# A change to a kernel

A Trainium2 kernel in Tile. Each change is traced through the code before it is run; then its result is given, and at the end why.

## The kernel

This version passes the check below. Parts that the changes do not touch are left out, as marked.

~~~python
from contextlib import ExitStack, nullcontext
import concourse.bass as bass
import concourse.tile as tile
from concourse import bass_isa, mybir
from concourse._compat import with_exitstack
from concourse.masks import make_identity
F32 = mybir.dt.float32
F32R = mybir.dt.float32r
BF16 = mybir.dt.bfloat16
U8 = mybir.dt.uint8
AF = mybir.ActivationFunctionType
ALU = mybir.AluOpType
AX = mybir.AxisListType
PSUM = bass.MemoryType.PSUM
P = 128
BN_EPS = 1e-6
LN_EPS = 1e-5
NEG_BIG = -9000000000000000.0
TINY = 1e-30
(G_ENC, B_ENC, MB_ENC, MG_ENC, MBETA_ENC, MB_DEC, MG_DEC, MBETA_DEC, Q_B, K_B) = range(10)
NPRM = 10
@with_exitstack
# ... lines 23 to 47 left out
):
    nc = tc.nc
    N, F = x.shape
    H = w0.shape[1]
    C = F // P
    NT = (N + P - 1) // P
    NFULL = N // P
    BLOCKS = [(i * P, min(P, N - i * P)) for i in range(NT)]
    BANK = 512
    Q = 32
    REST = N - NFULL * P
    assert 0 < REST <= Q and C * Q == P
    const = ctx.enter_context(tc.tile_pool(name="const", bufs=1))
    big = ctx.enter_context(tc.tile_pool(name="big", bufs=1))
    small = ctx.enter_context(tc.tile_pool(name="small", bufs=4))
    ident = const.tile([P, P], F32, name="ident")
    make_identity(nc, ident)
    prm_sb = const.tile([P, NPRM, C], F32, name="prm_sb")
    rdeg = const.tile([P, NT], F32, name="rdeg")
    ones = const.tile([P, P], F32, name="ones")
    nc.vector.memset(ones, 1.0)
    quarters = const.tile([P, C, Q], F32, name="quarters")
# ... lines 70 to 78 left out
    def rows_tile(name):
        return big.tile([P, NT, F], F32, tag="rows", name=name)
    def load_weight(pool, w, name):
        t = pool.tile([P, C, F], F32, tag=name, name=name)
        nc.sync.dma_start(t, w.rearrange("(c p) o -> p c o", p=P))
        return t
    def load_row(pool, v, name):
        t = pool.tile([P, F], F32, tag=name, name=name)
        nc.sync.dma_start(t, v.partition_broadcast(P))
        return t
    def inv_std(dst, var, eps):
        nc.vector.tensor_scalar(dst, var, eps, None, ALU.add)
        nc.scalar.activation(dst, dst, AF.Sqrt)
        nc.vector.reciprocal(dst, dst)
    def row_stats(y, n):
        st = small.tile([P, 6], F32, tag="ln_st", name="ln_st")
        nc.vector.bn_stats(st[:n], y)
        mv = small.tile([P, 2], F32, tag="ln_mv", name="ln_mv")
        nc.vector.bn_aggr(mv[:n], st[:n])
        rstd = small.tile([P, 1], F32, tag="ln_rstd", name="ln_rstd")
        inv_std(rstd[:n], mv[:n, 1:2], LN_EPS)
        return mv[:n, 0:1], rstd[:n]
    def layer_norm(dst, y, n):
        mean, rstd = row_stats(y, n)
        nc.vector.tensor_scalar(dst, y, mean, rstd, ALU.subtract, ALU.mult)
    def project_rows(ps, xt, w, n):
        for c in range(C):
            nc.tensor.matmul(ps[:n], xt[:, c, :n], w[:, c, :], start=(c == 0), stop=(c == C - 1))
    NHALF, HB, HP = 2, 3, 2
    HW = 2 * ((N + 3) // 4)
    assert HW <= HB * BANK and NT * P - N < P and NT % 2 == 0
    HSPAN = [(k * HW, min(HW, N - k * HW)) for k in range(NHALF)]
    BW = 2 * ((HW + 2 * HB - 1) // (2 * HB))
    HCH = [[(q * BW, min(BW, w - q * BW)) for q in range(HB)] for _, w in HSPAN]
    CHUNKS = [(h0 + q0, w) for (h0, _), ch in zip(HSPAN, HCH) for q0, w in ch]
    NCH = len(CHUNKS)
    PIECES = [(0, P), (P, CHUNKS[0][1] - P)] + CHUNKS[1:]
    SQ = 4
    SW = 2 * ((HW + 2 * SQ - 1) // (2 * SQ))
    SCH = [[(q * SW, min(SW, w - q * SW)) for q in range(SQ)] for _, w in HSPAN]
    BIG, GUARD = 1.0e30, 1.0 + 2.0**-21
    ORDER = list(range(NT // 2)) + [NT - 1] + list(range(NT // 2, NT - 1))
    ALONE, LAST = 3, 2
    assert ORDER.index(NT - 1) % 2 == ALONE % 2 == NT % 2 + 1
    KEPT = [(8, 11, 14, 18), (1, 4, 7, 9, 11, 14, 17, 20)]
    KEPT = [[ORDER[k] for k in places] for places in KEPT]
    zeros = const.tile([P, NT, NHALF], F32, name="zeros")
    nc.vector.memset(zeros, 0.0)
    dram = ctx.enter_context(tc.tile_pool(name="dram", bufs=1, space=bass.MemoryType.DRAM))
    adj_d = dram.tile([N, N], F32, name="adj_d")
    mqk_d = dram.tile([C, P, C, P], F32, name="mqk_d")
    wqT_d = dram.tile([P, C, P], F32, name="wqT_d")
    wkT_d = dram.tile([P, C, F], F32, name="wkT_d")
    qscale = float(1.0 / F**0.5)
    uq = const.tile([P, C], F32, name="uq")
    feats = ExitStack()
    pf = feats.enter_context(tc.tile_pool(name="feat", bufs=1, side="right"))
    with ExitStack() as l0:
        p0 = l0.enter_context(tc.tile_pool(name="l0", bufs=1))
        kept_d = {
            (hf, p, jt): dram.tile([P, HP, HW], F32, name=f"kept_{hf}_{p}_{jt}")
# ... lines 140 to 144 left out
        f1_d = dram.tile([H, N], F32, name="f1_d")
        SR = SQ * SW // 17
        assert SR <= P and SR * 17 == SQ * SW
        sum_d = dram.tile([H, NHALF, SQ, SW], F32, name="sum_d")
        rs_d = dram.tile([H, NHALF, SQ, SW], F32, name="rs_d")
        def feat_tile(name):
            return pf.tile([P, C, N], F32, tag="feat", name=name)
        ones32 = p0.tile([P, 32], F32, name="ones32")
        nc.vector.memset(ones32, 1.0)
        f2h = p0.tile([P, NT, H], F32, name="f2h")
        nc.vector.memset(f2h[:, NT - 1, :], 0.0)
        HR = (HB - 1) * Q + REST
        def copies(rows):
            for r in range(1, HB):
                nc.gpsimd.dma_start(rows[r * Q : r * Q + REST], rows[:REST])
        bm1 = p0.tile([P, C], F32, name="bm1")
        w0T_sb = p0.tile([P, H, P], F32, name="w0T_sb")
        xw = rows_tile("xw")
        xT_sb = feat_tile("xT_sb")
        def load_mlp(w, name):
            t = pf.tile([P, C, F], F32, tag="mlp_w", name=name)
            nc.sync.dma_start(t, w.rearrange("(c p) o -> p c o", p=P))
            return t
        def project(att, psum):
            held = pf.tile([P, C, F], F32, tag="mlp_w", name="held").rearrange("p c f -> p (c f)")
            w0x = held[:, : H * (P + 2)].rearrange("p (h e) -> p h e", h=H)
            v12 = att.tile([P, H, 2], F32, tag="v12", name="v12", bufs=1)
# ... lines 172 to 175 left out
            for ci, (c0, w) in enumerate(CHUNKS):
# ... lines 177 to 182 left out
                if HB <= ci and len(blocks) < 2:
                    j0 = P * len(blocks)
                    a = att.tile([P, HW], F32, tag="a", name="a", bufs=4)
# ... lines 186 to 188 left out
            pv = psum.tile([P, H, 2], F32, tag="psm0", name="pv")
# ... lines 190 to 196 left out
            stage, *f1b = [
                att.tile([P, HW], F32, tag="f1b", name=name, bufs=HP + 1)
                for name in ["f1_rows"] + ["f1b"] * HP
            ]
            def f1_rows(ci, dst):
                c0, w = CHUNKS[ci]
                pf = psum.tile([P, BANK], F32, tag=f"psm{ci % 2}", name="pf")
                for h in range(H):
                    nc.tensor.matmul(
                        pf[32 * h : 32 * h + 32, :w],
                        wv1[:, h, :],
                        xT_sb[:, h, c0 : c0 + w],
                        start=True,
                        stop=True,
                    )
                nc.vector.tensor_copy(dst[:, :w], pf[:, :w])
# ... lines 213 to 220 left out
            def values_of(jt):
                j0, n = BLOCKS[jt]
                pxw = psum.tile([P, H // HP, BANK], F32, tag=f"po{jt % HB}", name="pxw")
# ... lines 224 to 244 left out
            AT_ONCE = NT - 5
            for jt in range(AT_ONCE):
                values_of(jt)
            def rest(step):
                with tc.issue_after(step.ins):
                    for jt in range(AT_ONCE, NT):
                        values_of(jt)
                    for ci in range(HB, NCH):
                        c0, w = CHUNKS[ci]
                        f1c = att.tile([P, BW], F32, tag="rs", name="f1c")
                        f1_rows(ci, f1c)
                        nc.gpsimd.dma_start(f1_d[:, c0 : c0 + w], f1c[0 : 32 * H : 32, :w])
                    copies(xw[:, NT - 1, :])
                    copies(f2h[:, NT - 1, :])
                    nc.vector.tensor_scalar(bm1, prm_sb[:, MB_DEC, :], 1.0, None, ALU.subtract)
            return f1b, blocks, spread, rest
        def spread_sums(att, hf, p):
            w = HSPAN[hf][1]
            t = att.tile([P, HP, HW], F32, tag="rb", name="rb", bufs=1)
# ... lines 264 to 275 left out
        def attention_pass(values, first, att, psum, finish, f1b=None, blocks=(), spread=None, rest=None, taken={}):
            def count(hf, jt, att, a=None):
                h0, w = HSPAN[hf]
                j0, n = BLOCKS[jt]
                if a is None:
                    a = att.tile([P, HW], F32, tag="a", name="a", bufs=3)
                    nc.sync.dma_start(a[:n, :w], adj_d[j0 : j0 + n, h0 : h0 + w])
                z = att.tile([P, HW], U8, tag="z", name="z", bufs=1)
# ... lines 284 to 292 left out
            def form(hf, p, jt, att, prepare, f1b, tv):
# ... lines 294 to 298 left out
                else:
                    a = att.tile([P, HW], F32, tag="a", name="a", bufs=4 if first else 3)
# ... lines 301 to 316 left out
                if prepare:
                    z = att.tile([P, HW], F32, tag="z", name="z", bufs=1)
# ... lines 319 to 346 left out
            def sum_tiles():
                return [
                    psum.tile([P, BANK], F32, tag=f"psm{k}", name="psm", bufs=1) for k in range(HP)
                ]
# ... lines 351 to 354 left out
            for hf, (h0, w) in enumerate(HSPAN):
                for p in range(H // HP):
                    prepare = first and p == 0
                    if f1b is None or not prepare or hf > 0:
# ... lines 359 to 362 left out
                        if first:
                            f1b = [
                                att.tile([P, HW], F32, tag="f1b", name="f1b", bufs=HP + 1)
# ... lines 366 to 370 left out
                        else:
                            both = att.tile([P, HP, HW], F32, tag="f1b", name="f1b", bufs=2)
# ... lines 373 to 380 left out
                    for place, jt in enumerate(ORDER):
# ... lines 382 to 384 left out
                        t = att.tile([P, HP, HW], F32, tag="t", name="t", bufs=4)
# ... lines 386 to 404 left out
                        if po is None:
                            both = [
                                psum.tile([P, HP, BANK], F32, tag=f"po{q}", name="po", bufs=1)
# ... lines 408 to 434 left out
                        else:
                            whole, m = [], P
                            for k, tag in enumerate(("z", "pair")):
                                both = att.tile([P, HW], F32, tag=tag, name="pair", bufs=1)
# ... lines 439 to 457 left out
        def elu(pool, ps, w, bias=None, less=-1.0, dst=None, last=False):
            r = pool.tile([P, BW], F32, tag="elu_r", name="elu_r", bufs=4)[:, :w]
            m = pool.tile([P, BW], F32, tag="elu_m", name="elu_m", bufs=2)[:, :w]
# ... lines 461 to 464 left out
            if last:
                ready = small.tile([P, 1], F32, tag="ready", name="ready")
# ... lines 467 to 471 left out
        def stats_tile(name, k):
            return p0.tile([P, C, k, 6], F32, tag=name, name=name)
        def batch_scale(stats, gamma, name, more=0):
            mv = pf.tile([P, C, 2], F32, name=f"{name}_mv")
            for c in range(C):
                k = stats.shape[2] - (more if c + 1 < C else 0)
                nc.vector.bn_aggr(mv[:, c, :], stats[:, c, :k].rearrange("p k s -> p (k s)"))
            scale = pf.tile([P, C], F32, name=f"{name}_scale")
            inv_std(scale, mv[:, :, 1], BN_EPS)
            nc.vector.tensor_tensor(scale, scale, prm_sb[:, gamma, :], ALU.mult)
            return scale, mv[:, :, 0]
        ready = [None]
        def batch_shift(scale, mean, beta, name):
            shift = pf.tile([P, C], F32, name=f"{name}_shift")
            nc.vector.tensor_tensor(shift, mean, scale, ALU.mult)
            ready[0] = nc.vector.tensor_tensor(shift, prm_sb[:, beta, :], shift, ALU.subtract)
            return shift
# ... lines 489 to 504 left out
        bias = p0.tile([P, 2, C], F32, name="enc_bias")
        with (
            tc.tile_pool(name="att_a", bufs=2) as att,
            tc.tile_pool(name="ps_a", bufs=1, space=PSUM) as psum,
        ):
# ... lines 510 to 513 left out
            def keep(hf, p, po, sums):
# ... lines 515 to 524 left out
                sm = [att.tile([P, BW], F32, tag="rs", name="sm") for _ in range(HP)]
                if not final:
# ... lines 527 to 533 left out
                    few = att.tile([SR, HP, 17], F32, tag="few", name="few", bufs=1)
# ... lines 535 to 540 left out
                    def scaled(k, r, counted):
                        h = HP * p + k
                        q0, qw = SCH[hf][r]
                        dst = ft[:, h, h0 + q0 : h0 + q0 + qw]
                        if not counted:
                            nc.vector.tensor_tensor(dst, dst, rb[:, k, q0 : q0 + qw], ALU.mult)
                        else:
                            nc.vector.bn_stats(stats[:, h, SQ * hf + r, :], dst)
# ... lines 549 to 554 left out
                sel = att.tile([P, HW], F32, tag="a", name="sel", bufs=4)
# ... lines 556 to 560 left out
                for k in range(HP):
# ... lines 562 to 565 left out
                    for r, (q0, qw) in enumerate(SCH[hf]):
                        pb = psum.tile(
# ... lines 568 to 587 left out
            for name, w in (("wq", wq), ("wk", wk)):
                for part in range(2):
                    tag = "z" if len(raws) == 3 else "a"
                    t = att.tile([P, HW], F32, tag=tag, name=name, bufs=1 if tag == "z" else 4)
# ... lines 592 to 599 left out
            for k, wt in enumerate((wqT, wkT)):
                for o in range(C):
                    slot = o % 2
                    tp = psum.tile([P, BANK], F32, tag=f"psm{slot}", name="tp_w", bufs=1)
# ... lines 604 to 611 left out
        with (
            tc.tile_pool(name="att_c", bufs=1) as att,
            tc.tile_pool(name="ps_c", bufs=1, space=PSUM) as psum,
        ):
            mqk = emb[:, NT - 3 * C : NT - 2 * C, :]
            def merged(c):
                ps = psum.tile([P, F], F32, tag="misc", name="ps_m", bufs=2)
                for o in range(C):
                    nc.tensor.matmul(
                        ps,
                        wqT[:, o, c * P : (c + 1) * P],
                        wkT[:, o, :],
                        start=(o == 0),
                        stop=(o == C - 1),
                    )
                nc.scalar.activation(mqk[:, c, :], ps, AF.Copy, scale=qscale)
# ... lines 628 to 630 left out
            pm = small_product(
                psum.tile([P, F], F32, tag="misc", name="ps_shift", bufs=2),
# ... lines 633 to 656 left out
            pu = small_product(
                psum.tile([P, F], F32, tag="misc", name="ps_u", bufs=2),
# ... lines 659 to 664 left out
            for ci, (c0, w) in enumerate(CHUNKS):
                pss = []
                for o in range(C):
                    if o % HP == 0:
                        slot = (C * ci + o) // HP % HB
                        pair = psum.tile([P, HP, BANK], F32, tag=f"po{slot}", name="ps_mlp")
# ... lines 671 to 689 left out
                while turned < NT and sum(BLOCKS[turned]) <= c0 + w:
                    j0, n = BLOCKS[turned]
                    tp = psum.tile([P, C, P], F32, tag="misc", name="tp_emb", bufs=2)
# ... lines 693 to 726 left out
            def load_x(x_held, ci):
                c0, w = PIECES[ci]
                nc.sync.dma_start(
                    x_held[ci], xT[:, c0 : c0 + w].rearrange("(c p) j -> p c j", p=P)
                )
            def decode(hf, p, po, rb):
                h0, w = HSPAN[hf]
                if p == 0:
                    linked = att.tile([P, HW], BF16, tag="linked", name="linked")
# ... lines 736 to 743 left out
                def take(k, q):
                    h = HP * p + k
                    q0, qw = HCH[hf][q]
                    nc.vector.scalar_tensor_tensor(
                        t[:, h, q0 : q0 + qw],
                        po[HB * k + q][:, :qw],
                        scale2[:, h : h + 1],
                        rb[:, k, q0 : q0 + qw],
                        ALU.mult,
                        ALU.mult,
                    )
                def shifted(k, q):
                    h = HP * p + k
                    q0, qw = HCH[hf][q]
                    y = t[:, h, q0 : q0 + qw]
                    nc.vector.scalar_tensor_tensor(
                        y, y, shift2[:, h : h + 1], linked[:, q0 : q0 + qw], ALU.add, ALU.mult
                    )
                def turn(k, q):
                    h = HP * p + k
                    q0, qw = HCH[hf][q]
                    y = t[:, h, q0 : q0 + qw]
                    ps = po[HB * k + q]
                    if not final:
                        ps = psum.tile([P, BANK], F32, tag="misc", name="ps_y", bufs=2)
                    nc.tensor.matmul(ps[:, :qw], w0T_sb[:, h, :], y, start=True, stop=True)
                    elu(att, ps[:, :qw], qw, dst=y)
                def mlp(q, o, st, wide, part=None):
# ... lines 772 to 776 left out
                    ps = psum.tile([P, BANK], F32, tag="misc", name="ps_dec", bufs=2)
# ... lines 778 to 786 left out
                    if wide:
                        if o == 0:
                            st["r"] = att.tile([P, HP, HW], F32, tag="t", name="r_dec", bufs=4)
# ... lines 790 to 801 left out
                    def add(dst, y, r, o, nth):
                        nc.vector.tensor_tensor(dst, y, r, ALU.add)
                        nc.vector.bn_stats(stats[:, o, nth, :], dst)
# ... lines 805 to 816 left out
                def after(k, q):
                    shifted(k, q)
                    turn(k, q)
# ... lines 820 to 832 left out
                def begin(q):
                    for k in range(HP):
                        take(k, q)
                    for k in range(HP):
                        shifted(k, q)
                def turns(q):
                    for k in range(HP):
                        turn(k, q)
# ... lines 841 to 863 left out
                rest = [
                    att.tile([P, HP, HW], F32, tag="t", name=name, bufs=4).rearrange(
# ... lines 866 to 872 left out
                w1_sb = pf.tile([P, C, F], F32, tag="mlp_w", name="w1_sb")
# ... lines 874 to 893 left out
        dsum = small.tile([P, NT], F32, tag="dsum", name="dsum")
# ... lines 895 to 900 left out
    with (
        tc.tile_pool(name="l1", bufs=1) as p1,
        tc.tile_pool(name="l1ps", bufs=2, space=PSUM) as psum,
        ExitStack() as main,
    ):
        hid_hi = p1.tile([P, NT, F], F32R, name="hid_hi")
        hid_lo = p1.tile([P, NT, F], F32R, name="hid_lo")
        nc.gpsimd.memset(hid_hi[:, NT - 1, :].bitcast(F32), 0.0)
        work = main.enter_context(tc.tile_pool(name="l1w", bufs=2))
        with tc.tile_pool(name="l1a", bufs=1) as pre:
# ... lines 911 to 914 left out
            for ci, (c0, w) in enumerate(PIECES):
# ... lines 916 to 925 left out
                while turned < NT and sum(BLOCKS[turned]) <= c0 + w:
                    it = turned
                    i0, n = BLOCKS[it]
                    tp = psum.tile([P, C, P], F32, tag="po0", name="tp_out")
                    for c in range(C):
                        nc.tensor.transpose(tp[:n, c, :], ot[:, c, i0 : i0 + n], ident)
                    ps = psum.tile([P, F], F32, tag="po1", name="ps_hid")
# ... lines 933 to 935 left out
                    less = small.tile([P, 1], F32, tag="less", name="less")
                    nc.vector.tensor_scalar(less[:n], mean, rstd, -1.0, ALU.mult, ALU.mult)
                    nc.scalar.activation(xs[:n, it, :], rows, AF.Identity, bias=less[:n], scale=rstd)
                    full = pre.tile([P, F], F32, tag="full", name="full")
# ... lines 940 to 953 left out
        pw2 = l2_weights.enter_context(tc.tile_pool(name="l2wt", bufs=1, side="right"))
        G = 4
        later = []
        for g in range(0, NT, G):
# ... lines 958 to 965 left out
            pos = {
                it: psum.tile([P, F], F32, tag=f"po{it - g}", name="ps_nb", bufs=1 + (it - g < 2))
                for it in group
            }
            for jt, (j0, m) in enumerate(BLOCKS):
# ... lines 971 to 973 left out
                raw = work.tile([P, G * P], F32, tag="raw", name="raw", bufs=5)
                a = work.tile([P, G * P], F32R, tag="at", name="at", bufs=3)
# ... lines 976 to 1003 left out
    featp = ctx.enter_context(tc.tile_pool(name="featp", bufs=1))
    GROUP = 2
    HF = F // 2
    assert NT % GROUP == 0 and NFULL == NT - 1 and HF == 2 * P
    GROUPS = [[g, g + 1] for g in range(0, NT, GROUP)]
    NG = len(GROUPS)
    REMNANT = NG - 1
    GSPAN = [(g[0] * P, sum(BLOCKS[it][1] for it in g)) for g in GROUPS]
    GW = GROUP * P
    x2_d = dram.tile([N, F], F32, name="x2_d")
    x3_d = dram.tile([N, F], F32, name="x3_d")
    v3_d = dram.tile([N, F], F32, name="v3_d")
    def key_tile(name):
        t = featp.tile([P, C, NFULL * P + Q], F32, tag="keys", name=name)
        nc.vector.memset(t[:, :, N:], 0.0)
        return t
    def transpose_rows(psum, dst, rows, n, copy):
        tp = psum.tile([P, C, P], F32, tag="tp", name="tp")
        for c in range(C):
            nc.tensor.transpose(tp[:, c, :n], rows[:n, c * P : (c + 1) * P], ident[:n, :n])
        copy(dst, tp[:, :, :n])
    def project_wide(psum, w, xt, width, put):
        for o in range(C):
            ps = psum.tile([P, BANK], F32, tag="tp", name="ps_wide")
            for c in range(C):
                nc.tensor.matmul(
                    ps[:, :width],
                    w(c, o),
                    xt(c),
                    start=(c == 0),
                    stop=(c == C - 1),
                )
            put(o, ps[:, :width])
    def softmax_layer(att, psum, later, keys, vals, query, score, weigh, load_rest, finish, mirror):
        full, S, apart, vals4, po = vals
        def key_order(gi):
            half = NG // 2 + 1
            late = list(range(half)) + [REMNANT] + list(range(half, REMNANT))
            if not mirror:
                return late if gi else list(range(NG))
            early = [g for g in late if g < gi]
            late = [g for g in late if g >= gi]
            place = {g: (k + 0.5) / len(early) for k, g in enumerate(early)}
            place |= {g: (k + 0.5) / len(late) for k, g in enumerate(late)}
            order = sorted(place, key=place.get)
            assert order[0] != REMNANT
            return order
        kept = {
            (g, gi): dram.tile([GSPAN[gi][1], GW], F32, name=f"scores_{g}_{gi}")
# ... lines 1053 to 1055 left out
        def rows_of(g, dst, src):
            if g != REMNANT:
                return [(dst, src.rearrange("(b p) i -> p b i", p=P))]
            return [(dst[:, 0, :], src[:P]), (dst[:REST, 1, :], src[P:])]
        def load_a(gi, g):
            c0, w = GSPAN[gi]
            j0, m = GSPAN[g]
            a = att.tile([P, GROUP, GW], F32, tag="a", name="a_cols", bufs=4)
            src = adjT[j0 : j0 + m, c0 : c0 + w]
            if g != REMNANT:
                nc.sync.dma_start(a[:, :, :w], src.rearrange("(b p) i -> p b i", p=P))
                return a
            nc.vector.memset(a[:, 1, :], 0.0)
            nc.sync.dma_start(a[:, 0, :w], src[:P])
            for r in range(0, P, Q):
                nc.sync.dma_start(a[r : r + REST, 1, :w], src[P:])
            return a
        def one_score(st, k):
# ... lines 1074 to 1077 left out
            ps = psum.tile([P, GROUP, GW], F32, tag="ps_s", name="ps_s")
            e = att.tile([P, GROUP, GW], F32, tag="e", name="e", bufs=LAG + 2)
            sizes = [BLOCKS[it][1] for it in GROUPS[gi]]
            if mirror and g < gi:
                s = att.tile([P, GROUP, GW], F32, tag="q", name="s_kept", bufs=2)
# ... lines 1083 to 1091 left out
            else:
                own = mirror and g == gi
                for jb, jt in enumerate(GROUPS[g]):
                    j = BLOCKS[jt][0]
                    if jt == NT - 1:
                        parts = psum.tile([P, BANK], F32, tag="tp", name="ps_parts")
# ... lines 1098 to 1119 left out
                    if own and jb == 0 and g != REMNANT:
                        s = att.tile([P, GROUP, GW], F32, tag="x", name="s_own", bufs=4)
# ... lines 1122 to 1124 left out
            if mirror and g > gi:
                s = att.tile([P, GROUP, GW], F32, tag="x", name="s_raw", bufs=4)
# ... lines 1127 to 1131 left out
            if k == 1:
                st["mx"] = att.tile([P, GROUP, GW], F32, tag="mx", name="mx", bufs=1)
# ... lines 1134 to 1138 left out
        def in_pairs(g, w, do, *tiles):
            if g != REMNANT:
                do([t[:, :, :w] for t in tiles])
            else:
                do([t[:, 0, :w] for t in tiles])
                do([t[:REST, 1, :w] for t in tiles])
        def largest(st):
# ... lines 1146 to 1149 left out
            tp = psum.tile([P, C, P], F32, tag="tp", name="tp_mx")
            nm = small.tile([P, GROUP], F32, tag="nm", name="nm")
            dg = att.tile([P, GROUP, P], F32, tag="dg", name="dg", bufs=1)
# ... lines 1153 to 1168 left out
        def spread(st):
            gi, dg = st["gi"], st["dg"]
            w = GSPAN[gi][1]
            pb = psum.tile([P, BANK], F32, tag="tp", name="pb")
# ... lines 1173 to 1182 left out
            st["nmax"] = att.tile([P, GW], F32, tag="nmax", name="nmax", bufs=2)
            nc.scalar.copy(st["nmax"][:, :w], pb[:, :w])
        def begin_exp(st, k):
            w = GSPAN[st["gi"]][1]
            e = st["e"][k][:, :, :w]
            nm = st["nmax"][:, :w].unsqueeze(1).to_broadcast([P, GROUP, w])
            nc.vector.tensor_tensor(e, e, nm, ALU.add)
            nc.scalar.activation(e, e, AF.Exp)
        def end_exp(st, k):
# ... lines 1192 to 1194 left out
            if k == 0:
                st["acc"] = att.tile([P, GROUP, GW], F32, tag="acc", name="acc", bufs=1)
                nc.vector.tensor_copy(st["acc"][:, :, :w], e[:, :, :w])
            else:
                acc = st["acc"]
                in_pairs(g, w, lambda p: nc.vector.tensor_tensor(*p, ALU.add), acc, acc, e)
            if weigh:
                weigh(e[:, :, :w], load_a(gi, g)[:, :, :w])
            if g != REMNANT:
                t = att.tile([P, 2 * GROUP, P], F32, tag="T", name="T", bufs=2)
                if gi == REMNANT:
                    d = t.rearrange("p q i -> p (q i)")[:, :w]
                    nc.vector.tensor_tensor(d, e[:, 1, :w], e[:, 0, :w], ALU.subtract)
# ... lines 1208 to 1213 left out
                st.setdefault("t", {})[k] = t
            if k == NG - 1:
                row_sums(st)
        def row_sums(st):
            gi = st["gi"]
            pr = psum.tile([P, BANK], F32, tag="tp", name="pr")
            rs = small.tile([P, GROUP], F32, tag="rs", name="rs")
            for b, it in enumerate(GROUPS[gi]):
                n = BLOCKS[it][1]
                for jb in range(GROUP):
                    nc.tensor.matmul(
                        pr[:n, b : b + 1],
                        st["acc"][:, jb, b * P : b * P + n],
                        ones[:, 0:1],
                        start=(jb == 0),
                        stop=(jb == GROUP - 1),
                    )
                nc.vector.reciprocal(rs[:n, b : b + 1], pr[:n, b : b + 1])
            st["rs"] = rs
        def one_sum(st, k):
            gi, g = st["gi"], st["order"][k]
            w = GSPAN[gi][1]
            e = st["e"][k]
            last = k == NG - 1
            def product(bank, half, lhsT, rhs, rows=slice(0, P), first=None):
                nc.tensor.matmul(
                    po[bank][rows, half, :],
                    lhsT,
                    rhs,
                    start=(k == 0 and half == 0) if first is None else first,
                    stop=last,
                    skip_group_check=True,
                )
            if gi == REMNANT:
                i = [slice(0, P), slice(w - Q, w)]
                if g != REMNANT:
                    d = st["t"].pop(k).rearrange("p q i -> p (q i)")
                    v0, v1 = full[:, GROUP * g, :], full[:, GROUP * g + 1, :]
                    terms = [
                        (0, e[:, 0], v0[:, :HF]),
                        (0, e[:, 1], v1[:, :HF]),
                        (1, e[:, 0], S[:, g, 0, :]),
                        (1, d, v1[:, HF:]),
                    ]
                    for n, (half, x, v) in enumerate(terms):
                        product(0, half, x[:, i[0]], v, first=(k == 0 and n == 0))
                    for n, (half, x, v) in enumerate(terms):
                        product(
                            1, 0, x[:, i[1]], v, rows=slice(n * Q, (n + 1) * Q), first=(k == 0)
                        )
                else:
                    for jb, n in ((0, P), (1, REST)):
# ... lines 1266 to 1270 left out
                        for half in range(2):
                            quarter = 2 * half + jb
                            product(
                                1, 0, e[:n, jb, i[1]],
                                full[:n, NT - 2 + jb, half * HF : (half + 1) * HF],
                                rows=slice(quarter * Q, (quarter + 1) * Q),
                            )
                return
            i1, i2 = slice(0, P), slice(P, GW)
            if g == REMNANT:
                v = full[:, NT - 2, :]
                product(0, 1, e[:, 0, i1], v[:, :HF])
                product(2, 1, e[:, 0, i2], v[:, HF:])
                product(1, 1, e[:, 0, i1], v[:, HF:])
                product(3, 0, e[:, 0, i2], apart)
                for n, (bank, half, i) in enumerate(((0, 1, i1), (2, 1, i2), (1, 1, i1), (3, 0, i2))):
# ... lines 1287 to 1298 left out
        def end(st):
            gi, rs, r = st["gi"], st["rs"], st["r"]
            c = att.tile([P, GROUP, F], F32, tag="c", name="c", bufs=1)
            if gi == REMNANT:
                nc.scalar.copy(c[:, 1, :HF], po[1][:, 0, :])
                picked = psum.tile([P, BANK], F32, tag="tp", name="ps_po4")
                for n in range(C):
                    own = slice((n + 1) * Q - REST, (n + 1) * Q)
                    nc.tensor.matmul(
                        picked[:REST, n // 2 * HF : (n // 2 + 1) * HF],
                        ident[:, own],
                        c[:, 1, :HF],
                        start=(n % 2 == 0),
                        stop=(n % 2 == 1),
                    )
                parts = [po[0].rearrange("p h f -> p (h f)"), picked]
            else:
                at = [[c[:, b, h * HF : (h + 1) * HF] for h in range(2)] for b in range(GROUP)]
                add = lambda d, x, y: nc.vector.tensor_tensor(d, x, y, ALU.add)
                nc.scalar.copy(at[0][0], po[0][:, 0, :])
# ... lines 1319 to 1325 left out
                parts = [c[:, 0, :], c[:, 1, :]]
            for b, it in enumerate(GROUPS[gi]):
                n = BLOCKS[it][1]
                later.extend(finish(it, parts[b][:n], rs[:n, b : b + 1], r[:n, b, :]))
        states = {}
        total = NG * NG
        def score_step(t):
            gi, k = divmod(t, NG)
            if k == 0:
                states[gi] = {"gi": gi, "e": [], "q": query(gi), "order": key_order(gi)}
            one_score(states[gi], k)
            if k == 0 and gi > 0:
                spread(states[gi - 1])
        def score_end(t):
            gi, k = divmod(t, NG)
            if k == NG - 1:
                largest(states[gi])
                if t == total - 1:
                    spread(states[gi])
        def exp_step(t, do):
            if 0 <= t < total:
                do(states[t // NG], t % NG)
        def sum_step(t):
            gi, k = divmod(t, NG)
            if k == NG - 2:
                states[gi]["r"] = load_rest(gi)
            one_sum(states[gi], k)
            if k == NG - 1:
                end(states.pop(gi))
            return gi, states[gi]["order"][k] if gi in states else None
# ... lines 1356 to 1372 left out
    store = l2_values.enter_context(tc.tile_pool(name="store", bufs=1))
    sup = store.tile([P, NT, F], F32, name="sup")
    natt = const.tile([P, NT], F32, name="natt")
    nc.vector.memset(natt, -3.0e38)
    with (
        tc.tile_pool(name="l2w", bufs=2) as work,
        tc.tile_pool(name="l2ps", bufs=4, space=PSUM) as psum,
    ):
        PRE = [list(range(g, min(g + 3, NT))) for g in range(0, NT - 1, 3)]
        if NT % 3 == 1:
            PRE[-1].append(NT - 1)
        PW = sum(BLOCKS[it][1] for it in PRE[-1])
        for gi, group in enumerate(PRE):
# ... lines 1386 to 1388 left out
            xt = work.tile([P, C, max(PW, 3 * P)], F32, tag="xt", name="xt_g")
# ... lines 1390 to 1401 left out
            for b, it in enumerate(group):
                i0, n = BLOCKS[it]
                ps = psum.tile([P, F], F32, tag="pr", name="ps_sup")
                for c in range(C):
# ... lines 1406 to 1411 left out
                    )
                nc.scalar.copy(sup[:n, it, :], ps[:n])
                xn = work.tile([P, F], F32, tag="xn", name="xn")
                nc.vector.scalar_tensor_tensor(
# ... lines 1416 to 1425 left out
        m1 = small.tile([P, 1], F32, tag="m1", name="m1")
        nc.vector.tensor_reduce(m1, natt, AX.X, ALU.max)
        m2 = small.tile([P, 1], F32, tag="m2", name="m2")
        nc.gpsimd.partition_all_reduce(m2, m1, P, bass_isa.ReduceOp.max)
        nc.vector.tensor_scalar(m2, m2, -1.0, None, ALU.mult)
        s1 = small.tile([P, 1], F32, tag="s1", name="s1")
        nc.scalar.activation(natt, natt, AF.Exp, bias=m2, accum_out=s1)
        s2 = small.tile([P, 1], F32, tag="s2", name="s2")
        nc.gpsimd.partition_all_reduce(s2, s1, P, bass_isa.ReduceOp.add)
        nc.vector.reciprocal(s2, s2)
        nc.vector.tensor_scalar(natt, natt, s2, None, ALU.mult)
    l2_weights.close()
    LAG = NG + 1
    with (
        tc.tile_pool(name="att", bufs=2) as att,
        tc.tile_pool(name="att_ps", bufs=2, space=PSUM) as psum,
    ):
        neg_big = att.tile([P, 1], F32, name="neg_big", bufs=1)
        nc.vector.memset(neg_big, NEG_BIG)
        later = []
        held = rows_tile("held").rearrange("p t f -> p (t f)")
        taken = [0]
        def room(size):
            taken[0] += size
            assert taken[0] <= NT * F
            return held[:, taken[0] - size : taken[0]]
        S = room(REMNANT * 3 * HF).rearrange("p (g k f) -> p g k f", g=REMNANT, k=3)
        apart = room(HF)
        vals4 = room(HF)
# ... lines 1455 to 1457 left out
        po = [
            psum.tile([P, GROUP, HF], F32, tag=f"po{b}", name="po", bufs=1) for b in range(4)
        ]
        vals = sup, S, apart, vals4, po
        def combine(g):
            v0, v1 = sup[:, GROUP * g, :], sup[:, GROUP * g + 1, :]
            b11, b12, b21, b22 = v0[:, :HF], v0[:, HF:], v1[:, :HF], v1[:, HF:]
            tt = nc.vector.tensor_tensor
            tt(S[:, g, 0, :], b12, b22, ALU.add)
            tt(S[:, g, 2, :], b11, b12, ALU.subtract)
            tt(S[:, g, 1, :], S[:, g, 0, :], b11, ALU.subtract)
            tt(b12, b21, S[:, g, 1, :], ALU.subtract)
        def combine_rest():
            v, few = sup[:, NT - 2, :], sup[:REST, NT - 1, :]
            nc.vector.tensor_tensor(apart, v[:, :HF], v[:, HF:], ALU.subtract)
            for n, half in enumerate((0, 1, 1, 0)):
                nc.gpsimd.dma_start(
                    vals4[n * Q : n * Q + REST], few[:, half * HF : (half + 1) * HF]
                )
            own = slice(3 * Q, 3 * Q + REST)
            nc.gpsimd.dma_start(less4[own], few[:, HF:])
            nc.vector.tensor_tensor(vals4[own], vals4[own], less4[own], ALU.subtract)
        def masked(e, ps, a):
            nc.scalar.activation(a, a, AF.Identity, bias=neg_big[: a.shape[0]], scale=1.0e30)
            nc.vector.scalar_tensor_tensor(e, a, NEG_BIG, ps, ALU.max, ALU.min)
        def times_adj(e, a):
            nc.vector.tensor_tensor(e, e, a, ALU.mult)
        def load_rows(src):
            def load(gi):
                i0, w = GSPAN[gi]
                r = att.tile([P, GROUP, F], F32, tag="r", name="r", bufs=1)
                if gi != REMNANT:
                    nc.sync.dma_start(
                        r, src[i0 : i0 + w].rearrange("(b p) f -> p b f", p=P)
                    )
                else:
                    nc.sync.dma_start(r[:, 0, :], src[i0 : i0 + P])
                    nc.sync.dma_start(r[:REST, 1, :], src[i0 + P : i0 + w])
                return r
            return load
        def finish2(it, po, rs, y):
            i0, n = BLOCKS[it]
            nc.vector.tensor_tensor(rs, rs, natt[:n, it : it + 1], ALU.mult)
            nc.vector.scalar_tensor_tensor(y, po, rs, y, ALU.mult, ALU.add)
            def norm():
                layer_norm(y, y, n)
                transpose_rows(psum, hT[:, :, i0 : i0 + n], y, n, nc.scalar.copy)
            def project():
                ps = psum.tile([P, F], F32, tag="tp", name="ps_v")
                project_rows(ps, hT[:, :, i0 : i0 + n], wv_sb, n)
                v = att.tile([P, F], F32, tag="T", name="v3", bufs=2)
                nc.scalar.copy(v[:n], ps[:n])
                nc.gpsimd.dma_start(v3_d[i0 : i0 + n], v[:n])
                nc.gpsimd.tensor_tensor(y, y, bv_sb[:n], ALU.add)
                nc.gpsimd.dma_start(x3_d[i0 : i0 + n], y)
            return [norm, project]
        step2, order2 = softmax_layer(
# ... lines 1515 to 1522 left out
            load_rows(x2_d),
            finish2,
            True,
        )
        mqk = []
        def weights3():
            for o in range(C):
                t = att.tile([P, C, P], F32, tag="x", name=f"mqk{o}", bufs=4)
                nc.sync.dma_start(t, mqk_d[o])
                mqk.append(t)
        def query(gi):
            c0, w = GSPAN[gi]
            q = att.tile([P, C, GW], F32, tag="q", name="q", bufs=2)
# ... lines 1536 to 1545 left out
        def biased(e, ps, a):
            nc.vector.scalar_tensor_tensor(e, a, 2.0, ps, ALU.mult, ALU.add)
        def finish3(it, po, rs, y):
            i0, n = BLOCKS[it]
            nc.vector.scalar_tensor_tensor(y, po, rs, y, ALU.mult, ALU.add)
            def rest():
                layer_norm(y, y, n)
                queue = nc.sync if it in GROUPS[-1] else nc.gpsimd
                queue.dma_start(out[i0 : i0 + n, :], y)
            return [rest]
        step3, _ = softmax_layer(
# ... lines 1557 to 1564 left out
            load_rows(x3_d),
            finish3,
            False,
        )
        def reload(g):
            i0, w = GSPAN[g]
            if g != REMNANT:
                nc.gpsimd.dma_start(
                    sup[:, GROUP * g : GROUP * (g + 1), :],
                    v3_d[i0 : i0 + w].rearrange("(b p) f -> p b f", p=P),
                )
            else:
                nc.gpsimd.dma_start(sup[:, NT - 2, :], v3_d[i0 : i0 + P])
                nc.gpsimd.dma_start(sup[:REST, NT - 1, :], v3_d[i0 + P : i0 + w])
        steps = NG * NG
        start3 = steps + 5
        last2 = steps + LAG - 1
        nc.sync.dma_start(wv_sb, wv.rearrange("(c p) o -> p c o", p=P))
        nc.sync.dma_start(bv_sb, bv.partition_broadcast(P))
        final = [g for g in order2(REMNANT) if g != REMNANT]
        for t in range(start3 + steps + LAG):
            if t == steps:
                weights3()
            if t < steps + LAG:
                step2(t, LAG)
            if t >= start3:
                step3(t - start3, LAG)
            if 1 <= t <= REMNANT:
                combine(t - 1)
            if t == NG:
                combine_rest()
            k = t - (last2 - NG + 1)
            if 0 <= k < NG and order2(REMNANT)[k] != REMNANT:
                reload(order2(REMNANT)[k])
            if 2 <= k < NG + 2:
                g = order2(REMNANT)[k - 2]
                if g != REMNANT:
                    combine(g)
# ... lines 1603 to 1613 left out
    def cols(v):
        return np.asarray(v).reshape(4, 128).T
# ... lines 1616 to 1651 left out
def kernel(**inputs):
# ... lines 1653 to 1657 left out
    for name, a in _laid_out(inputs).items():
        a = np.ascontiguousarray(a)
        arrays[f"in_{name}_dram"] = a
        args.append(
            nc.dram_tensor(
# ... lines 1663 to 1665 left out
    args.append(
        nc.dram_tensor("out_0_dram", inputs["x"].shape, F32, kind="ExternalOutput").ap()
# ... lines 1668 to 1673 left out
~~~

## The check

Each version is built for the chip and then run in the instruction-level simulator with its race detector on. The run must end, and the outputs must be finite and agree with the reference within bounds. A version can fail by a data race, a semaphore race, a deadlock, NaN or inf, wrong values, a read of memory that it has not written, or a refusal by the build. The simulator fills memory that was never written with NaN and refuses most reads of bytes that still belong to an earlier tile. Tile gives a tile its slot at its first write; tiles of one tag take their slots in the order in which the code first writes them, while other ready work may be reordered; a deadlock over slots is found when the kernel is built. The race detector takes semaphore waits and drains, with what follows from them, as order. Queue order serves between TensorE's matmuls and transposes, except in the row-tile case below; on another engine it does not order a compute instruction's write after an earlier compute instruction's read, whatever the distance. It also counts as data races, when nothing orders them, two engines on one PSUM bank and 32-partition quadrant, reads included; two matmuls from different row tiles of one tiling mode into one bank and quadrant; and two Pool instructions in which different Q7 cores both read or both write the same 16 partitions, the cores being counted from each operand's start partition. A wait on an engine's compute instruction covers its earlier compute instructions. Most reads of SBUF or PSUM bytes last written under another tensor's name are refused, padding included.

## Change 1, to the kernel above

~~~diff
--- before.py
+++ after.py
@@ -1013,6 +1013,7 @@
     x2_d = dram.tile([N, F], F32, name="x2_d")
     x3_d = dram.tile([N, F], F32, name="x3_d")
     v3_d = dram.tile([N, F], F32, name="v3_d")
+    v2_d = dram.tile([P, NG - 1, HF], F32, name="v2_d")
     def key_tile(name):
         t = featp.tile([P, C, NFULL * P + Q], F32, tag="keys", name=name)
         nc.vector.memset(t[:, :, N:], 0.0)
@@ -1034,7 +1035,9 @@
                     stop=(c == C - 1),
                 )
             put(o, ps[:, :width])
-    def softmax_layer(att, psum, later, keys, vals, query, score, weigh, load_rest, finish, mirror):
+    def softmax_layer(
+        att, psum, later, keys, vals, query, score, weigh, load_rest, finish, mirror, plain_from
+    ):
         full, S, apart, vals4, po = vals
         def key_order(gi):
             half = NG // 2 + 1
@@ -1200,7 +1203,7 @@
                 in_pairs(g, w, lambda p: nc.vector.tensor_tensor(*p, ALU.add), acc, acc, e)
             if weigh:
                 weigh(e[:, :, :w], load_a(gi, g)[:, :, :w])
-            if g != REMNANT:
+            if g != REMNANT and gi < plain_from:
                 t = att.tile([P, 2 * GROUP, P], F32, tag="T", name="T", bufs=2)
                 if gi == REMNANT:
                     d = t.rearrange("p q i -> p (q i)")[:, :w]
@@ -1216,18 +1219,20 @@
                 row_sums(st)
         def row_sums(st):
             gi = st["gi"]
+            w = GSPAN[gi][1]
+            acc = st["acc"]
+            nc.vector.tensor_tensor(acc[:, 0, :w], acc[:, 0, :w], acc[:, 1, :w], ALU.add)
             pr = psum.tile([P, BANK], F32, tag="tp", name="pr")
             rs = small.tile([P, GROUP], F32, tag="rs", name="rs")
             for b, it in enumerate(GROUPS[gi]):
                 n = BLOCKS[it][1]
-                for jb in range(GROUP):
-                    nc.tensor.matmul(
-                        pr[:n, b : b + 1],
-                        st["acc"][:, jb, b * P : b * P + n],
-                        ones[:, 0:1],
-                        start=(jb == 0),
-                        stop=(jb == GROUP - 1),
-                    )
+                nc.tensor.matmul(
+                    pr[:n, b : b + 1],
+                    acc[:, 0, b * P : b * P + n],
+                    ones[:, 0:1],
+                    start=True,
+                    stop=True,
+                )
                 nc.vector.reciprocal(rs[:n, b : b + 1], pr[:n, b : b + 1])
             st["rs"] = rs
         def one_sum(st, k):
@@ -1247,14 +1252,13 @@
             if gi == REMNANT:
                 i = [slice(0, P), slice(w - Q, w)]
                 if g != REMNANT:
-                    d = st["t"].pop(k).rearrange("p q i -> p (q i)")
                     v0, v1 = full[:, GROUP * g, :], full[:, GROUP * g + 1, :]
-                    terms = [
-                        (0, e[:, 0], v0[:, :HF]),
-                        (0, e[:, 1], v1[:, :HF]),
-                        (1, e[:, 0], S[:, g, 0, :]),
-                        (1, d, v1[:, HF:]),
-                    ]
+                    terms = [(0, e[:, 0], v0[:, :HF]), (0, e[:, 1], v1[:, :HF])]
+                    if gi < plain_from:
+                        d = st["t"].pop(k).rearrange("p q i -> p (q i)")
+                        terms += [(1, e[:, 0], S[:, g, 0, :]), (1, d, v1[:, HF:])]
+                    else:
+                        terms += [(1, e[:, 0], v0[:, HF:]), (1, e[:, 1], v1[:, HF:])]
                     for n, (half, x, v) in enumerate(terms):
                         product(0, half, x[:, i[0]], v, first=(k == 0 and n == 0))
                     for n, (half, x, v) in enumerate(terms):
@@ -1277,6 +1281,23 @@
                             )
                 return
             i1, i2 = slice(0, P), slice(P, GW)
+            if gi >= plain_from:
+                for jb, jt in enumerate(GROUPS[g]):
+                    if jt != NT - 1:
+                        for b, i in enumerate((i1, i2)):
+                            nc.tensor.matmul(
+                                po[b].rearrange("p h f -> p (h f)"),
+                                e[:, jb, i],
+                                full[:, jt, :],
+                                start=(k == 0 and jb == 0),
+                                stop=last,
+                                skip_group_check=True,
+                            )
+                        continue
+                    for n, bank, half, i in ((0, 0, 0, i1), (1, 1, 1, i2), (0, 1, 0, i2), (2, 0, 1, i1)):
+                        own = slice(n * Q, n * Q + REST)
+                        product(bank, half, e[own, 1, i], vals4[own])
+                return
             if g == REMNANT:
                 v = full[:, NT - 2, :]
                 product(0, 1, e[:, 0, i1], v[:, :HF])
@@ -1312,6 +1333,8 @@
                         stop=(n % 2 == 1),
                     )
                 parts = [po[0].rearrange("p h f -> p (h f)"), picked]
+            elif gi >= plain_from:
+                parts = [po[b].rearrange("p h f -> p (h f)") for b in range(GROUP)]
             else:
                 at = [[c[:, b, h * HF : (h + 1) * HF] for h in range(2)] for b in range(GROUP)]
                 add = lambda d, x, y: nc.vector.tensor_tensor(d, x, y, ALU.add)
@@ -1411,6 +1434,8 @@
                         stop=(c == C - 1),
                     )
                 nc.scalar.copy(sup[:n, it, :], ps[:n])
+                if it % GROUP == 0 and it < NT - GROUP:
+                    nc.gpsimd.dma_start(v2_d[:, it // GROUP, :], sup[:, it, HF:])
                 xn = work.tile([P, F], F32, tag="xn", name="xn")
                 nc.vector.scalar_tensor_tensor(
                     xn[:n],
@@ -1436,6 +1461,7 @@
         nc.vector.tensor_scalar(natt, natt, s2, None, ALU.mult)
     l2_weights.close()
     LAG = NG + 1
+    PLAIN_FROM = 6
     with (
         tc.tile_pool(name="att", bufs=2) as att,
         tc.tile_pool(name="att_ps", bufs=2, space=PSUM) as psum,
@@ -1523,6 +1549,7 @@
             load_rows(x2_d),
             finish2,
             True,
+            PLAIN_FROM,
         )
         mqk = []
         def weights3():
@@ -1565,6 +1592,7 @@
             load_rows(x3_d),
             finish3,
             False,
+            NG,
         )
         def reload(g):
             i0, w = GSPAN[g]
@@ -1581,7 +1609,6 @@
         last2 = steps + LAG - 1
         nc.sync.dma_start(wv_sb, wv.rearrange("(c p) o -> p c o", p=P))
         nc.sync.dma_start(bv_sb, bv.partition_broadcast(P))
-        final = [g for g in order2(REMNANT) if g != REMNANT]
         for t in range(start3 + steps + LAG):
             if t == steps:
                 weights3()
@@ -1593,6 +1620,10 @@
                 combine(t - 1)
             if t == NG:
                 combine_rest()
+            k = t - (PLAIN_FROM * NG - NG + LAG)
+            if 0 <= k < NG and order2(PLAIN_FROM - 1)[k] != REMNANT:
+                g = order2(PLAIN_FROM - 1)[k]
+                nc.gpsimd.dma_start(sup[:, GROUP * g, HF:], v2_d[:, g, :])
             k = t - (last2 - NG + 1)
             if 0 <= k < NG and order2(REMNANT)[k] != REMNANT:
                 reload(order2(REMNANT)[k])
~~~

### Trace

1. The diff, hunk by hunk.
- New DRAM tile `v2_d`, `[P, NG - 1, HF]`.
- `softmax_layer` gains `plain_from`.
- `end_exp`: the `T` tile block is skipped for `gi >= plain_from`.
- `row_sums`: VectorE adds `acc[:, 1, :w]` into `acc[:, 0, :w]`; one matmul per column of `pr` (tag `tp`).
- `one_sum`, `gi == REMNANT`: plain terms from `full` replace `S` and `d`.
- `one_sum`, new branch: whole-bank matmuls into `po[0]`, `po[1]`, and four `product` calls with `e[own, 1, i]`, `vals4[own]`.
- `end`: `parts` become `po[0]`, `po[1]`.
- `l2w` loop: GpSimd DMA `sup[:, it, HF:]` to `v2_d`.
- `PLAIN_FROM = 6` for layer 2, `NG` for layer 3.
- `final` is removed.
- Main loop: GpSimd DMA from `v2_d` back into `sup[:, GROUP * g, HF:]`.

2. Sizes. `HF == 2 * P` gives HF = 256, F = 512, C = 4. `KEPT` indexes `ORDER[20]` and NT is even, so NT ≥ 22; N is not printed. With NT = 22: NG = 11, REMNANT = 10, LAG = 12. Layer 2 runs plain for gi = 6..10; layer 3 has `gi < 11` always and keeps its old path. `po[b]` is 2 × 256 × 4 = 2048 bytes, exactly one bank.

3. `v2_d`. Saves run for it = 0, 2, ..., 18 (`it < 20`), indices 0..9 of 10, each a full 128-row block just written by `nc.scalar.copy(sup[:n, it, :], ps[:n])`. Program order puts them before `combine`, whose `tt(b12, b21, S[:, g, 1, :], ALU.subtract)` overwrites that half at t = 1..10. Tile adds the waits for the read-then-write. Both DMA sides are fp32 and shaped `[128, 256]`.

4. Is the restore timed between the last old reader and the first plain reader? `k = t - (66 - 11 + 12) = t - 67`. The body of `step` is left out. The printed range `t < steps + LAG` and `last2 = steps + LAG - 1` fit `sum_step(t - LAG)`. Then at t = 67 + k the sum index is 55 + k, which is gi = 5, place k, reading group `order2(5)[k]`; the restore of that group follows in the same trip. The last restore is at t = 77, and the first plain sum (66) is at t = 78. The same arithmetic gives the existing reload: `last2 - NG + 1` = 122, sum index 110, gi = 10. The two offsets agree, so values are restored in time. The second `combine` round starts at t = 124, after its own reload and after the gi = 10 sum of that group.

5. `row_sums`. `acc[:, :, :w]` is written whole at `k == 0`, where `order[0] != REMNANT`. The add therefore reads written bytes on all 128 partitions, and the sum over jb is unchanged. The second `start=True` on column 1 clears bank bits but not data, and column 0 is a finished single matmul. The reciprocal and the next matmul on one bank are serialised by Tile, the engines being different.

6. `T` tile and `final`. In plain groups neither `st["t"]` is set nor popped: the new branch returns before the old code, and the remnant branch pops only under `gi < plain_from`. Lines 1208 to 1213 lie inside the skipped block. Whether lines 1603 to 1613 use `final` is not printed; no printed line does.

7. Accumulation in the plain branch. At k = 0, jb = 0 both banks get `start=True` over 512 columns; later matmuls add. The remnant key group cannot be first, by the assert. `product` with half 0 has `start=(k == 0 and half == 0)`, false here.

8. Values of the four remnant products. `combine_rest` fills `vals4` quarters with halves (0, 1, 1, 0). Tuples: (n 0, bank 0, half 0, i1), (n 1, bank 1, half 1, i2), (n 0, bank 1, half 0, i2), (n 2, bank 0, half 1, i1). Each half meets a quarter holding that half, and quarter 3, the difference, is avoided. That `e[32:.., 1]` and `e[64:.., 1]` carry copies of the remnant rows is set in `one_score`, left out; `load_a` copies the mask to all four quarters, which fits.

9. Which row tiles and banks do those four use? The Trainium skill, "TensorE: Matmul & The Clock Gate", states that the row tile follows the start partition of `lhsT` and `rhs`. With REST ≤ 32 and 128 output partitions:
- first: rows from 0, bank `po[0]`, columns 0..255;
- second: rows from 32, bank `po[1]`, columns 256..511;
- third: rows from 0, bank `po[1]`, columns 0..255;
- fourth: rows from 64, bank `po[0]`, columns 256..511.
All four have the same tile shape and write all four quadrants.

10. Does anything order the second against the third, or the first against the fourth? Both pairs are different row tiles in one bank and quadrant. The Trainium skill, "PSUM — Partial Sum Buffer", states that different row tiles cannot access one bank at the same time and that software must synchronise them; disjoint columns in a bank still collide. The check's own rule says queue order does not serve across row tiles. Tile gives two TensorE instructions queue order only. The old remnant loop spreads its four quarters over banks 0, 2, 1, 3, one each; the new tuple folds them onto two banks. The four calls are consecutive, with no drain and no other engine's instruction between them. All read the same `e` and `vals4`, so any wait on those producers is met before the first and says nothing on TensorE completion. The second and third are adjacent: rows 32 and rows 0 both write `po[1]`. This is an unordered bank conflict, first at gi = 6 when the remnant group comes up, and again for gi = 7, 8, 9.

11. Remnant query group. The plain terms use 128-row operands into `po[0]` and into column quadrants of `po[1]`, so the row tile is 0 throughout; `first` flags are unchanged.

12. `end` in the plain case. `finish2` reads `po` at once through `scalar_tensor_tensor(y, po, rs, y, ...)`: one PSUM tensor input, `rs` a pointer scalar, legal on VectorE. The next group's `start=True` matmul waits on that read through Tile. The tile `c` is declared and, for gi = 6..9, never touched. A tile takes its slot at first write, so it holds none; whether the builder objects to it is not determined by the printed lines. The deferred `norm` and `project` do not read `po`.

13. Weighing. Steps 3 to 8 show correct data and timing, and no SBUF or PSUM is added. The one fault found is that of step 10, which arises on every schedule because matmuls keep their order and nothing separates them. A build refusal from unseen lines or the unused `c` would come earlier but has no printed support. The forecast is a data race: two row tiles writing bank `po[1]`, then `po[0]`, in the new remnant loop.

Verdict before the run: it fails with a data race (chance of passing: 12 in 100).

### Result

The version failed with a data race.

~~~text
PsumBankConflict: PSUM bank conflict (core 0): PE WRITE(po_7794) and the earlier PE WRITE(po_7794) both use PSUM bank 1, partitions 0-31, and nothing orders them: the earlier instruction is PE instruction #4673 and engine PE is only synchronized with PE instructions through #4657. PSUM collision: two Tensor Engine matmuls from different row tiles (stationary operands at SBUF partitions 32 and 0, tiling mode 32x128) write the same PSUM bank quadrant (partitions 0-127 and 0-127) without ordering. The PE array runs different row tiles of one tiling mode concurrently; on trn2 this is NRT error 1004 (PSUM_COLLISION) at 4 or more fp32 columns per matmul and silently wrong sums at 1-2 columns.
Prior Instruction I-10983 :  PE Matmult out=[dt.float32@po_7794_set+256:[[512, 128], [1, 256]]] in=[dt.float32@held_7792_set+368384:[[11264, 20], [1, 256]], dt.float32@e_10459_set+16768:[[512, 20], [1, 128]]] start_tensor_calc=False stop_tensor_calc=False tile_size=(32, 128) tile_position=(32, 0) 
Current Instruction I-10984 :  PE Matmult out=[dt.float32@po_7794_set:[[512, 128], [1, 256]]] in=[dt.float32@held_7792_set+7936:[[11264, 20], [1, 256]], dt.float32@e_10459_set+384:[[512, 20], [1, 128]]] start_tensor_calc=False stop_tensor_calc=False tile_size=(32, 128) tile_position=(0, 0) 
~~~

## Trying a fix

Step 10 found this. `po_7794` is `po[1]`: the prior write, at +256, is the n = 1 product from rows 32, and the current one is n = 0 from rows 0. A repair must keep each bank on one row tile; `full[:REST, NT - 1, :]` holds both halves at rows 0.

~~~diff
--- before.py
+++ after.py
@@ -1284,18 +1284,14 @@
             if gi >= plain_from:
                 for jb, jt in enumerate(GROUPS[g]):
-                    if jt != NT - 1:
-                        for b, i in enumerate((i1, i2)):
-                            nc.tensor.matmul(
-                                po[b].rearrange("p h f -> p (h f)"),
-                                e[:, jb, i],
-                                full[:, jt, :],
-                                start=(k == 0 and jb == 0),
-                                stop=last,
-                                skip_group_check=True,
-                            )
-                        continue
-                    for n, bank, half, i in ((0, 0, 0, i1), (1, 1, 1, i2), (0, 1, 0, i2), (2, 0, 1, i1)):
-                        own = slice(n * Q, n * Q + REST)
-                        product(bank, half, e[own, 1, i], vals4[own])
+                    n = BLOCKS[jt][1]
+                    for b, i in enumerate((i1, i2)):
+                        nc.tensor.matmul(
+                            po[b].rearrange("p h f -> p (h f)"),
+                            e[:n, jb, i],
+                            full[:n, jt, :],
+                            start=(k == 0 and jb == 0),
+                            stop=last,
+                            skip_group_check=True,
+                        )
                 return
             if g == REMNANT:
~~~

Every plain matmul now starts at partition 0, so neither bank sees two row tiles of one mode. `combine_rest` only reads `sup[:REST, NT - 1, :]`, and the remnant query already multiplies these rows in the same way. No tile or bank is added. The remaining risk is a fault hidden behind this one, in the restore from `v2_d` or its timing; steps 3 and 4 argue against it, but the body of `step` is left out. Chance of passing: 88 in 100.

The patched version passed the check.

The pass confirms that one `[:REST]` matmul per bank, with both operands at partition 0, is ordered and gives values within bounds. This cures the fault in the simulator; it was not run on a chip. One row tile per bank was not the only repair, as the "must" above has it: a wait between the products of different row tiles in one bank would also order them. The patch gives up the remnant's spread over row tiles in the plain branch, and `vals4` is no longer read there. The sums for gi = 6 to 9 stay plain, and the printed code shows no other place to mend.

## Why change 1 failed

The rule that decides the case is in the Trainium skill, "PSUM — Partial Sum Buffer": different row tiles must not write one bank and quadrant at once, disjoint columns included, and software must order them. Queue order is not enough for that.

Before the change, the remnant loop for gi < `REMNANT` sent its four quarters to banks 0, 2, 1 and 3, one each, so no two of them met. The fault is real on a chip too: at 256 columns that page gives error 1004 (not run).

The trace in hindsight. The forecast was right. Steps 9 and 10 decided it: they named the reported pair, rows 32 then 0 into `po[1]`. The runs confirm step 2's assumed NT = 22 (row of 11264 = 22 × 512) and give REST = 20. The build accepted the untouched `c` and the removed `final`, settling what steps 6 and 12 left open. Step 4 rested on the left-out `step`; the patched version keeps the restore offset and passes, which supports it in the simulator. Step 8's copies at rows 32 and 64 are no longer read by the plain branch, so the pass does not test them there. Step 10's second pair, on `po[0]`, went unreported, and the patched version removes it together with the first.

To carry over. When a change reassigns the PSUM banks of matmuls whose operands start at different 32-partition offsets, list row tile, bank and output quadrants for each call in the run. Two different row tiles of one tiling mode need separate banks, separate output quadrants or a wait or an explicit drain between them; separate columns of one bank and quadrant are not enough.
